# A change to a kernel

A Trainium2 kernel in raw Bass. Each change is traced through the code before it is run; then its result is given, and at the end why.

## The inputs

From the reference program:

~~~python
kernel_name = 'mk_hybrid_d2_jaxref_r8_a6b881'
~~~

The reference program's inputs, by name, type and shape:

~~~text
L0_attn_a_x: float32 [2, 1024, 128]
L0_attn_a_Wq: float32 [128, 128]
L0_attn_a_bq: float32 [128]
L0_attn_a_Wk: float32 [128, 128]
L0_attn_a_bk: float32 [128]
L0_attn_a_Wv: float32 [128, 128]
L0_attn_a_bv: float32 [128]
L0_attn_a_Wo: float32 [128, 128]
L0_attn_a_bo: float32 [128]
L0_attn_b_wqk: float32 [128, 128]
L0_attn_b_wov: float32 [128, 128]
L0_ffn_gate_w: float32 [8, 128]
L0_ffn_w1: float32 [8, 128, 128]
L0_ffn_b1: float32 [8, 128]
L0_ffn_w2: float32 [8, 128, 128]
L0_ffn_b2: float32 [8, 128]
L0_ffn_w3: float32 [8, 128, 128]
L0_ffn_b3: float32 [8, 128]
L0_ffn_sw1: float32 [256, 128]
L0_ffn_sw2: float32 [256, 128]
L0_ffn_sw3: float32 [128, 256]
L1_attn_a_Wq: float32 [128, 128]
L1_attn_a_bq: float32 [128]
L1_attn_a_Wk: float32 [128, 128]
L1_attn_a_bk: float32 [128]
L1_attn_a_Wv: float32 [128, 128]
L1_attn_a_bv: float32 [128]
L1_attn_a_Wo: float32 [128, 128]
L1_attn_a_bo: float32 [128]
L1_attn_a_pos_emb: float32 [1, 8, 125]
L1_attn_b_qA: float32 [4, 4, 4]
L1_attn_b_qS: float32 [4, 32, 32]
L1_attn_b_qb: float32 [128]
L1_attn_b_kA: float32 [4, 4, 4]
L1_attn_b_kS: float32 [4, 32, 32]
L1_attn_b_kb: float32 [128]
L1_attn_b_vA: float32 [4, 4, 4]
L1_attn_b_vS: float32 [4, 32, 32]
L1_attn_b_vb: float32 [128]
L1_attn_b_oA: float32 [4, 4, 4]
L1_attn_b_oS: float32 [4, 32, 32]
L1_attn_b_ob: float32 [128]
L1_attn_b_g1: float32 [128]
L1_attn_b_b1: float32 [128]
L1_attn_b_g2: float32 [128]
L1_attn_b_b2: float32 [128]
L1_ffn_Wqkv: float32 [6, 128, 3072]
L1_ffn_q_scale: float32 [6, 64]
L1_ffn_k_scale: float32 [6, 64]
L1_ffn_Wo: float32 [6, 1024, 128]
L1_ffn_ln_g: float32 [6, 128]
L1_ffn_ln_b: float32 [6, 128]
L1_ffn_W1: float32 [6, 128, 682]
L1_ffn_b1: float32 [6, 682]
L1_ffn_W2: float32 [6, 341, 128]
L1_ffn_b2: float32 [6, 128]
~~~

## The kernel

This version passes the check below. Parts that the changes do not touch are left out, as marked.

~~~python
from contextlib import ExitStack
import numpy as np
import concourse.bass as bass
from concourse import mybir
F32 = mybir.dt.float32
BF16 = mybir.dt.bfloat16
ALU = mybir.AluOpType
ACT = mybir.ActivationFunctionType
AX = mybir.AxisListType.X
P = 128
B, L, D = 2, 1024, 128
NT = B * L // P
TB = L // P
NG = NT // 4
EPS = 1e-5
NEG = -3.0e38
FAR = -1.0e25
A_WIN, A_H, A_DH = 64, 16, 8
E_N, I_SH = 8, 256
H, DH = 16, 8
DEPTH, LH, LD, LW = 6, 16, 64, 32
INNER = LH * LD
HID = int(D * 4 * 2 / 3)
HCH = [128, 128, HID - 256]
HALF = LD // 2
def over(ap, axis, shape):
    return ap.unsqueeze(axis).to_broadcast(shape)
class Chain:
    def __init__(self, engine, sem):
        self.engine, self.sem, self.n = engine, sem, 0
    def step(self, instruction):
        self.n += 1
        instruction.then_inc(self.sem, 1)
    def wait(self):
        self.engine.wait_ge(self.sem, self.n)
def build(nc, t, out):
    ctx = ExitStack()
    with ctx:
        te, ve, ac, gp, sp = nc.tensor, nc.vector, nc.scalar, nc.gpsimd, nc.sync
        every = []
        def signals(names):
            made = [ctx.enter_context(nc.semaphore(n)) for n in names.split()]
            every.extend(made)
            return made
# ... lines 45 to 48 left out
        V, G = Chain(ve, dve_own), Chain(gp, pool_own)
        PS = ctx.enter_context(nc.psum_tensor("PS", [P, 8, 512], F32))
        def flat(a, b):
            return PS[:, a:b, :].rearrange("p a b -> p (a b)")
        X = sb("X", P, NT, D)
        ident = sb("ident", P, P)
# ... lines 55 to 71 left out
        def load(*pairs):
            for dst, src in pairs:
                sp.dma_start(dst, src).then_inc(loaded, 16)
            sp.wait_ge(loaded, 16 * len(pairs))
# ... lines 76 to 88 left out
        def norm_root(g):
            gp.wait_ge(var_out, g + 1)
            gp.tensor_tensor(rstd[:, g % 2, :], rstd[:, g % 2, :], minus_half[:, 0:4], ALU.pow).then_inc(rstd_out)
        def norm_apply(g, src, xn, turned=True, affine=None):
# ... lines 93 to 128 left out
        qk_mm, v_mm, sc_mm, p_turn, pv_mm, o_turn, o_mm = signals("a_qk_mm a_v_mm a_sc_mm a_p_turn a_pv_mm a_o_turn a_o_mm")
        kT_out, qT_out, exp_out, pT_out, oT_out = signals("a_kT_out a_qT_out a_exp_out a_pT_out a_oT_out")
        km_out, vc_out, sub_out, o_out, add_out, bias_out = signals(
            "a_km_out a_vc_out a_sub_out a_o_out a_add_out a_bias_out")
        def window_attention():
            with ExitStack() as own:
                def sl(name, *shape):
                    return own.enter_context(nc.sbuf_tensor("a_" + name, list(shape), F32))
                W_K, VR = A_WIN + P, 4
                wq, wk, wv, wo = (sl(n, P, D) for n in ("wq", "wk", "wv", "wo"))
# ... lines 139 to 144 left out
                vc = sl("vc", P, VR, 2, A_H, A_DH + 1)
# ... lines 146 to 150 left out
                G.wait()
# ... lines 152 to 155 left out
                sp.wait_ge(loaded, 16 * 11)
                fence()
                def xw(i, a, b):
# ... lines 159 to 174 stand in the diff
                        te.matmul(PS[:, 0, P:P + W_K], wk[:, :], xw(i, 0, W_K), start=True, stop=True).then_inc(qk_mm)
                    def scores(i, k):
                        par = i % 2
                        te.wait_ge(qT_out, i + 1)
# ... lines 179 to 181 left out
                        for c in range(2):
                            for g in (2 * k, 2 * k + 1):
                                rows = slice(32 * g, 32 * g + 32)
                                m = te.matmul(PS[A_WIN * c:A_WIN * (c + 1), 4 + g, :], qT[rows, par, A_WIN * c:A_WIN * (c + 1)],
                                              kTm[rows, par, :, A_WIN * c:A_WIN * c + P], start=True, stop=True)
                        m.then_inc(sc_mm)
                    def turn(i, n):
# ... lines 189 to 217 stand in the diff
                    te.wait_ge(xT_out, NG)
# ... lines 219 to 244 stand in the diff
                        if i >= 1:
                            ac.wait_ge(km_out, i)
                        ac.activation(kT[:, :], PS[:, 0, P:P + W_K], ACT.Identity, bias=bk[:, 0:1]).then_inc(kT_out)
                        if i >= 2:
                            ac.wait_ge(sc_mm, 2 * (i - 1))
                        ac.activation(qT[:, i % 2, :], PS[:, 0, 0:P], ACT.Identity, bias=bq[:, 0:1]).then_inc(qT_out)
                    def exponent(i, k):
                        sh = S[:, i % 2, 8 * k:8 * k + 8, :]
                        ac.wait_ge(sub_out, 2 * i + k + 1)
                        ac.activation(sh, sh, ACT.Exp, scale=float(A_DH) ** -0.5).then_inc(exp_out)
                    def turned(i, n):
                        ac.wait_ge(p_turn, 4 * i + n + 1)
                        if i >= 2:
                            ac.wait_ge(pv_mm, i - 1)
                        ac.copy(pT[:, i % 2, 4 * n:4 * n + 4, :].rearrange("p a b -> p (a b)"), PS[:, 2 + n % 2, :]).then_inc(pT_out)
                    for g in range(NG):
# ... lines 261 to 287 stand in the diff
                        banks = PS[:, 4 + 2 * k:6 + 2 * k, :].rearrange("p b (h k) -> p (b h) k", k=P)
                        m8 = mx[:, 8 * k:8 * k + 8]
                        ve.wait_ge(sc_mm, 2 * i + k + 1)
                        if i % TB == 0:
                            V.step(ve.tensor_scalar(banks[0:A_WIN, :, 0:A_WIN], banks[0:A_WIN, :, 0:A_WIN], NEG, None, ALU.add))
                            V.wait()
                        V.step(ve.tensor_reduce(m8, banks, AX, ALU.max))
                        V.wait()
                        if i >= 2:
# ... lines 297 to 303 stand in the diff
                        if i >= 1:
                            ve.wait_ge(o_turn, i)
                        ve.tensor_tensor(o[:, :].rearrange("p (h d) -> p h d", h=A_H), got[:, :, 0:A_DH],
                                         over(rs[:, :], 2, [P, A_H, A_DH]), ALU.mult).then_inc(o_out)
                    def residual(i):
                        ve.wait_ge(o_mm, i + 1)
                        ve.wait_ge(bias_out, 1)
                        ve.tensor_tensor(X[:, i, :], PS[:, 3, 0:D], X[:, i, :], ALU.add).then_inc(add_out)
                    norm_stats(0, X)
                    for g in range(NG):
                        if g < NG - 1:
                            norm_stats(g + 1, X)
# ... lines 316 to 328 stand in the diff
                            values_copy(i + 2)
                def pool():
                    for g in range(NG):
                        norm_root(g)
                    for i in range(NT):
# ... lines 334 to 337 left out
                        gp.tensor_tensor(kTm[:, par, :, :], over(kT[:, :], 1, [P, 4, W_K]),
                                         over(headmask[:, :], 2, [P, 4, W_K]), ALU.mult).then_inc(km_out)
                        if i == 1:
                            gp.wait_ge(xn_out, NG)
                            gp.tensor_tensor(X[:, :, :], X[:, :, :], over(bo[:, :], 1, [P, NT, D]), ALU.add).then_inc(bias_out)
                pe()
                act()
                dve()
# ... lines 346 to 360 stand in the diff
                sw3 = sl("sw3", P, 2, D)
                lower = sl("lower", P, E_N, E_N)
                sc = sl("sc", P, NT, E_N)
                mask = sl("mask", P, NT, E_N)
# ... lines 365 to 376 stand in the diff
                     (sw12[:, :], t["f_sw12T"]), (sw3[:, :, :], t["f_sw3T"].rearrange("(c p) d -> p c d", p=P)),
                     (lower[:, :, :].rearrange("p a b -> p (a b)"), row("f_lower", E_N * E_N)))
                fence()
                def xt(i):
# ... lines 381 to 400 stand in the diff
                        te.matmul(PS[:, 4, :], xt(i), sw12[:, :], start=True, stop=True).then_inc(up_mm)
                    def down(i):
                        for n, bank in ((0, 7), (1, 5)):
                            te.wait_ge(hT_out, 2 * i + n + 1)
                            if i >= 1 and n == 0:
                                te.wait_ge(y_out, 2 * i - 1)
# ... lines 407 to 417 stand in the diff
                        m.then_inc(z_mm)
# ... lines 419 to 439 stand in the diff
                    ac.wait_ge(scores_out, 1)
# ... lines 441 to 466 stand in the diff
                        ve.wait_ge(sc_exp, 1)
                        V.step(ve.tensor_reduce(r1[:, :], sc[:, :, :], AX, ALU.add))
                        V.wait()
                        V.step(ve.reciprocal(r1[:, :], r1[:, :]))
# ... lines 471 to 476 stand in the diff
                        ve.tensor_tensor(gt4, rival, own_s, ALU.is_gt)
                        V.step(ve.tensor_tensor(eq4, rival, own_s, ALU.is_equal))
                        V.wait()
                        V.step(ve.tensor_tensor(eq[:, :, :], eq[:, :, :],
                                                over(lower[:, :, :].rearrange("p a b -> p (a b)"), 1, [P, NT, E_N * E_N]), ALU.mult))
                        V.wait()
                        V.step(ve.tensor_tensor(gt[:, :, :], gt[:, :, :], eq[:, :, :], ALU.add))
# ... lines 484 to 543 stand in the diff
                pool()
                fence()
        q_mm, xv_mm, s_mm, s_turn, out_mm = signals("b_q_mm b_xv_mm b_s_mm b_s_turn b_out_mm")
        exp1_out, pT1_out, QT_out, XV_out, S_out, nmx_out, rs_out, oadd_out = signals(
            "b_exp_out b_pT_out b_QT_out b_XV_out b_S_out b_nmx_out b_rs_out b_add_out")
        def causal_attention():
            with ExitStack() as own:
                def sl(name, *shape):
                    return own.enter_context(nc.sbuf_tensor("b_" + name, list(shape), F32))
# ... lines 553 to 560 left out
                def pe():
                    def scores(i):
                        bank = 2 * (i % 2)
                        if i >= 2:
                            te.wait_ge(S_out, i - 1)
                        for n in range(2):
                            at = A_WIN + (i // TB) * L + n * 512
                            m = te.matmul(PS[:, bank + n, :], QT[:, i * P:(i + 1) * P], XNT[:, at:at + 512], start=True, stop=True)
                        m.then_inc(s_mm)
                    def values(i):
# ... lines 571 to 587 left out
                    for g in range(NG):
# ... lines 589 to 595 left out
                        for j in range(4):
                            at = A_WIN + (4 * g + j) * P
# ... lines 598 to 606 left out
                def act():
                    def exponent(i):
                        par = i % 2
                        ac.wait_ge(nmx_out, i + 1)
                        if i >= 2:
                            ac.wait_ge(rs_out, i - 1)
                        ac.activation(S[:, par, :], S[:, par, :], ACT.Exp, bias=nmx[:, par:par + 1],
                                      accum_out=sm[:, par:par + 1]).then_inc(exp1_out)
# ... lines 615 to 625 left out
                def dve():
                    def scores(i):
# ... lines 628 to 658 left out
                def pool():
                    for g in range(NG):
                        norm_root(g)
# ... lines 662 to 675 left out
                def sl(name, *shape):
                    return own.enter_context(nc.sbuf_tensor("c_" + name, list(shape), F32))
# ... lines 678 to 767 left out
                def pool():
                    for g in range(NG):
                        norm_root(g)
# ... lines 771 to 809 left out
        def linear_attention():
            f, S4 = 4, D // 4
            with ExitStack() as own:
                def sl(name, *shape):
                    return own.enter_context(nc.sbuf_tensor("d_" + name, list(shape), F32))
# ... lines 815 to 904 left out
                def dve_attend():
                    at = np.float32(np.pi / 2) * np.arange(1, B + 1, dtype=np.float32) / np.float32(B)
# ... lines 907 to 961 left out
        sq_out, V_out, r_copy, e_out, wT_out, ov_out, ot_out, ln_out, y0_out = signals(
            "l_sq_out l_V_out l_r_copy l_exp_out l_wT_out l_O_out l_oT_out l_ln_out l_y0_out")
        rq_out, rk_out, ssr_out, ss_out, rn_out, ms_out, rsum_out, y_add = signals(
# ... lines 965 to 970 left out
        NL, FG = NT * DEPTH, NG * DEPTH
        def local_stack(tag):
            with ExitStack() as own:
                def sl(name, *shape, dtype=F32):
                    return own.enter_context(nc.sbuf_tensor(tag + name, list(shape), dtype))
# ... lines 976 to 980 left out
                w2 = sl("w2", P, 2, 3, D)
                b1 = sl("b1", P, 2, 2, 3)
# ... lines 983 to 985 left out
                mask = sl("mask", P, 2, 2 * LW, dtype=BF16)
                ident_b = sl("ident_b", P, P, dtype=BF16)
                sq = sl("sq", P, 2, INNER)
                ssq, y0, itm = (sl(n, P, 2 * LH) for n in ("ssq", "y0", "itm"))
# ... lines 990 to 999 left out
                sm, rs = sl("sm", P, 2 * 8), sl("rs", P, 2 * 8)
                O, oT = sl("O", P, 8, 2, LD), sl("oT", P, 8, P)
# ... lines 1002 to 1014 stand in the diff
                UP = (0, 4, 2)
                def phase(s, k):
                    g, r = divmod(s - k, 4)
                    return g if r == 0 and 0 <= g < FG else None
                def past(s, k):
                    return max(0, min(FG, (s - k) // 4 + 1))
                def at_ge(engine, sem, value):
                    if value > 0:
                        engine.wait_ge(sem, value)
# ... lines 1024 to 1027 left out
                def pe():
# ... lines 1029 to 1032 left out
                    def scores(n):
# ... lines 1034 to 1073 left out
                    def project_v(n):
                        te.wait_ge(rq_out, min(n + 3, NL))
                        for r in range(2):
                            wv = weights(n, 2 * INNER, 3 * INNER).rearrange("p (c r d) -> p r c d", r=2, d=LD)[:, r, :, :]
# ... lines 1078 to 1085 left out
                    def values(n):
# ... lines 1087 to 1112 left out
                    def output(n):
                        te.wait_ge(ot_out, 2 * n + 2)
                        te.wait_ge(ms_out, 2 * min(n + 2, NL))
                        at_ge(te, y_add, n)
                        for c in range(8):
                            m = te.matmul(PS[:, 5, 0:D], oT[:, c, :], wo[:, layer(n) % 2, c, :], start=(c == 0), stop=(c == 7))
                        m.then_inc(out_pr)
# ... lines 1120 to 1124 left out
                    def up(s, g, c):
                        l, n, bank = g // NG, HCH[c], UP[c]
# ... lines 1127 to 1136 left out
                    def down(s, g):
                        te.wait_ge(h_out, 3 * g + 3)
                        te.wait_ge(ms_out, 2 * min(s + 1, NL))
                        for j in range(4):
                            for c, n in enumerate((P, P, HCH[2] + 1)):
                                m = te.matmul(PS[:, 4, j * D:(j + 1) * D], hT[0:n, c, j * P:(j + 1) * P], w2[0:n, g // NG % 2, c, :],
                                              start=(c == 0), stop=(c == 2))
                        m.then_inc(f_down)
# ... lines 1145 to 1150 left out
                    for s in range(-2, 4 * FG + 8):
                        widened, narrowed, turned = phase(s, 6), phase(s, 7), phase(s, 8)
# ... lines 1153 to 1182 left out
                def act():
# ... lines 1184 to 1199 left out
                    def squares(n, c):
                        at_ge(ac, ssr_out, 2 * n + c - 1 if n else 0)
                        for b in range(2):
                            ac.wait_ge((q_pr, k_pr)[c], 2 * n + b + 1)
                            ac.activation(sq[:, c, b * 512:(b + 1) * 512], PS[:, 2 * c + b, :], ACT.Square).then_inc(sq_out)
                    def values_out(n):
                        ac.wait_ge(val_mm, n + 1)
                        at_ge(ac, ot_turn, 2 * n)
                        for r in range(2):
                            ac.copy(O[:, :, r, :], PS[:, 6 + r, :].rearrange("p (c d) -> p c d", d=LD)).then_inc(ov_out)
# ... lines 1210 to 1218 left out
                    def turned(n, c):
                        for b in range(2):
                            ac.wait_ge(r_turn, 4 * n + (0 if c else 2) + b + 1)
                            at_ge(ac, sim_mm, n)
                            if c and n % 2:
                                at_ge(ac, halo_out, (n - 1) // 2)
                            lo = slot(n)
                            dst = kT[:, 4 * b:4 * b + 4, lo:lo + P] if c else qT[:, 4 * b:4 * b + 4, :]
                            ac.copy(dst, PS[:, 2 * c + b, :].rearrange("p (c q) -> p c q", c=4)).then_inc(r_copy)
                    def copy_x(count, g):
# ... lines 1229 to 1233 left out
                        ac.copy(XST[64:, g * 512 + 1:g * 512 + 1 + n], PS[64:, 4, 0:n]).then_inc(XST_out)
# ... lines 1235 to 1240 left out
                    def copy_norm(g):
# ... lines 1242 to 1245 left out
                        ac.activation(xnT[:, :], PS[:, 4, :], ACT.Identity, scale=lng[:, l % 2, :], bias=lnb[:, l % 2, :]).then_inc(nT_out)
                    def gelu(g, c):
                        n, at = HCH[c], 3 * g + c
                        ac.wait_ge(f_up, at + 1)
                        at_ge(ac, h_out, at - 1)
                        ac.activation(gl[0:n, at % 2, :], PS[0:n, UP[c], :], ACT.Gelu, bias=b1[0:n, g // NG % 2, 1, c:c + 1]).then_inc(gelu_out)
                    ac.preload_act_table_set("natural_log_exp_and_others")
                    for g in range(NG):
# ... lines 1254 to 1272 stand in the diff
                        if 1 <= s <= NL:
                            output_turned(s - 1)
                        if widened is not None:
                            copy_norm(widened)
                        if xT is not None and xT < FG - NG:
# ... lines 1278 to 1287 left out
                def dve():
                    def softmax(n):
# ... lines 1290 to 1296 left out
                        ve.tensor_tensor(Pm[:, n % 2, :, 0, :], banks[0], over(mx[:, 0, :], 2, [P, 8, 2 * LW]), ALU.subtract).then_inc(ms_out)
                        V.wait()
                        ve.tensor_tensor(Pm[:, n % 2, :, 1, :], banks[1], over(mx[:, 1, :], 2, [P, 8, 2 * LW]), ALU.subtract).then_inc(ms_out)
                    def rotate(n, c):
# ... lines 1301 to 1307 left out
                        for b in range(2):
                            ve.wait_ge(sq_out, 4 * n + 2 * c + b + 1)
# ... lines 1310 to 1317 left out
                    def sums(n):
                        ve.wait_ge(e_out, 2 * n + 2)
                        V.wait()
                        V.step(ve.tensor_reduce(sm[:, :], Pm[:, n % 2, :, :, :].rearrange("p c r k -> p (c r) k"), AX, ALU.add))
                        V.wait()
# ... lines 1323 to 1335 stand in the diff
                        if l:
                            ve.wait_ge(x_turn, NG * l + i // 4 + 1)
                        else:
                            ve.wait_ge(x_turn, i // 4 + 1)
                        ve.tensor_tensor(Y[:, i, :], PS[:, 5, 0:D], Y[:, i, :], ALU.add).then_inc(y_add)
                    def statistics(g):
                        ve.wait_ge(shifted, 64 * (g // 2 + 1) + 48 * ((g + 1) // 2))
                        V.wait()
# ... lines 1344 to 1347 left out
                        V.wait()
# ... lines 1349 to 1351 left out
                        V.wait()
                        ve.tensor_tensor(fneg[:, :], zero[:, :], fmv[:, :, 0], ALU.subtract)
                        ve.tensor_tensor(frs[:, :], fmv[:, :, 1], eps[:, :], ALU.add).then_inc(fvar_out)
                    def middle(g):
                        ve.wait_ge(froot_out, g + 1)
                        at_ge(ve, xnorm_out, g)
                        ve.tensor_tensor(fmid[:, :], fneg[:, :], frs[:, :], ALU.mult).then_inc(fmid_out)
                    def gate(g, c):
                        n, at = HCH[c], 3 * g + c
                        ve.wait_ge(gelu_out, at + 1)
# ... lines 1362 to 1377 left out
                    for s in range(-2, 4 * FG + 8):
                        widened, narrowed, measured = phase(s, 6), phase(s, 7), phase(s, 5)
# ... lines 1380 to 1575 left out
    scale = ((half + f(0.4 * LD)) / f(1.4 * LD))[None, :] ** power[:, None]
    scale = np.concatenate([scale, scale], -1)
# ... lines 1578 to 1598 left out
        for part in "ASb":
# ... lines 1600 to 1623 left out
~~~

## The check

Each version is built for the chip and then run in the instruction-level simulator with its race detector on. The run must end, and the outputs must be finite and agree with the reference within bounds. A version can fail by a data race, a semaphore race, a deadlock, NaN or inf, wrong values, a read of memory that it has not written, or a refusal by the build. The simulator fills memory that was never written with NaN and refuses most reads of bytes that still belong to an earlier tile.

## Change 1, to the kernel above

~~~diff
--- before.py
+++ after.py
@@ -159,16 +159,16 @@
                     return XNT[:, i * P + a:i * P + b]
                 def pe():
                     def project_v(i):
-                        if i >= 4:
-                            te.wait_ge(o_out, i - 3)
                         if i >= 1:
                             te.wait_ge(vc_out, i)
+                        if i >= 3:
+                            te.wait_ge(pT_out, 4 * (i - 3) + 3)
                         for c in range(2):
-                            m = te.matmul(PS[:, 1, c * P:(c + 1) * P], xw(i, A_WIN * c, A_WIN * c + P), wv[:, :], start=True, stop=True)
+                            m = te.matmul(PS[:, 2, c * P:(c + 1) * P], xw(i, A_WIN * c, A_WIN * c + P), wv[:, :], start=True, stop=True)
                         m.then_inc(v_mm)
                     def project_qk(i):
-                        if i >= 4:
-                            te.wait_ge(oT_out, i - 3)
+                        if i >= 5:
+                            te.wait_ge(oT_out, i - 4)
                         if i >= 1:
                             te.wait_ge(qT_out, i)
                         te.matmul(PS[:, 0, 0:P], wq[:, :], xw(i, A_WIN, W_K), start=True, stop=True)
@@ -189,29 +189,34 @@
                         te.wait_ge(exp_out, 2 * i + n // 2 + 1)
                         if 4 * i + n >= 2:
                             te.wait_ge(pT_out, 4 * i + n - 1)
-                        if i >= 2 and n == 1:
-                            te.wait_ge(add_out, i - 1)
+                        if n == 0:
+                            te.wait_ge(vc_out, min(i + 3, NT))
+                        if i >= 3 and n == 1:
+                            te.wait_ge(add_out, i - 2)
                         for h in range(4):
                             m = te.transpose(PS[:, 2 + n % 2, h * P:(h + 1) * P], S[:, i % 2, 4 * n + h, :], ident[:, :])
                         m.then_inc(p_turn)
-                    def values(i):
-                        te.wait_ge(vc_out, min(i + 4, NT))
-                        te.wait_ge(pT_out, 4 * i + 4)
-                        if i >= 1:
+                    def values(i, n):
+                        te.wait_ge(vc_out, i + 1)
+                        te.wait_ge(pT_out, 4 * i + n + 1)
+                        if i >= 1 and n == 0:
                             te.wait_ge(o_out, i)
-                        for h in range(A_H):
+                        for h in range(4 * n, 4 * n + 4):
                             for c in range(2):
-                                m = te.matmul(PS[A_WIN * c:A_WIN * (c + 1), 1, 2 * P + h * (A_DH + 1):2 * P + (h + 1) * (A_DH + 1)],
+                                m = te.matmul(PS[A_WIN * c:A_WIN * (c + 1), 1, h * (A_DH + 1):(h + 1) * (A_DH + 1)],
                                               pT[:, i % 2, h, A_WIN * c:A_WIN * (c + 1)], vc[:, i % VR, c, h, :],
                                               start=True, stop=True)
-                        m.then_inc(pv_mm)
+                        if n == 3:
+                            m.then_inc(pv_mm)
                     def turn_o(i):
                         te.wait_ge(o_out, i + 1)
-                        te.wait_ge(qT_out, min(i + 4, NT))
+                        te.wait_ge(qT_out, min(i + 5, NT))
                         te.transpose(PS[:, 0, 0:P], o[:, :], ident[:, :]).then_inc(o_turn)
                     def output(i):
                         te.wait_ge(oT_out, i + 1)
-                        te.wait_ge(pT_out, 4 * min(i + 2, NT))
+                        te.wait_ge(pT_out, 4 * min(i + 3, NT))
+                        if i >= 1:
+                            te.wait_ge(add_out, i)
                         te.matmul(PS[:, 3, 0:D], oT[:, :], wo[:, :], start=True, stop=True).then_inc(o_mm)
                     for g in range(NG):
                         norm_turn(g, xn4[:, g % 2, :, :])
@@ -219,26 +224,36 @@
                     for i in range(2):
                         project_qk(i)
                         project_v(i)
-                    for i in range(NT + 3):
+                    for i in range(NT + 4):
+                        turned, valued, out = 1 <= i <= NT, 2 <= i < NT + 2, 3 <= i < NT + 3
                         if i < NT:
                             scores(i, 0)
-                        if i >= 3:
-                            output(i - 3)
-                        if 2 <= i < NT + 2:
-                            values(i - 2)
-                        if 1 <= i <= NT:
+                        if i >= 4:
+                            output(i - 4)
+                        if turned:
                             turn(i - 1, 0)
+                        if valued:
+                            values(i - 2, 0)
+                        if out:
+                            turn_o(i - 3)
+                        if turned:
                             turn(i - 1, 1)
+                        if valued:
+                            values(i - 2, 1)
                         if i < NT:
                             scores(i, 1)
-                        if 1 <= i <= NT:
+                        if turned:
                             turn(i - 1, 2)
+                        if valued:
+                            values(i - 2, 2)
+                        if i + 2 < NT:
+                            project_qk(i + 2)
+                        if turned:
                             turn(i - 1, 3)
-                        if 2 <= i < NT + 2:
-                            turn_o(i - 2)
+                        if valued:
+                            values(i - 2, 3)
                         if i + 2 < NT:
                             project_v(i + 2)
-                            project_qk(i + 2)
                 def act():
                     def project(i):
                         ac.wait_ge(qk_mm, i + 1)
@@ -261,27 +276,33 @@
                         norm_copy(g, kept_T(g))
                     for i in range(2):
                         project(i)
-                    for i in range(NT + 2):
-                        for k in range(2):
-                            if i < NT:
-                                exponent(i, k)
-                            if 1 <= i <= NT:
-                                turned(i - 1, 2 * k)
-                                turned(i - 1, 2 * k + 1)
-                        if i >= 2:
-                            ac.wait_ge(o_turn, i - 1)
-                            if i >= 3:
-                                ac.wait_ge(o_mm, i - 2)
+                    for i in range(NT + 3):
+                        if 1 <= i <= NT:
+                            turned(i - 1, 0)
+                        if i >= 3:
+                            ac.wait_ge(o_turn, i - 2)
+                            if i >= 4:
+                                ac.wait_ge(o_mm, i - 3)
                             ac.copy(oT[:, :], PS[:, 0, 0:P]).then_inc(oT_out)
+                        if 1 <= i <= NT:
+                            turned(i - 1, 1)
+                        if i < NT:
+                            exponent(i, 0)
+                        if 1 <= i <= NT:
+                            turned(i - 1, 2)
                         if i + 2 < NT:
                             project(i + 2)
+                        if 1 <= i <= NT:
+                            turned(i - 1, 3)
+                        if i < NT:
+                            exponent(i, 1)
                 def dve():
                     def values_copy(i):
                         ve.wait_ge(v_mm, i + 1)
                         if i >= VR:
                             ve.wait_ge(pv_mm, i - VR + 1)
                         for c in range(2):
-                            m = ve.tensor_tensor(vc[:, i % VR, c, :, 0:A_DH], PS[:, 1, c * P:(c + 1) * P].rearrange("p (h d) -> p h d", h=A_H),
+                            m = ve.tensor_tensor(vc[:, i % VR, c, :, 0:A_DH], PS[:, 2, c * P:(c + 1) * P].rearrange("p (h d) -> p h d", h=A_H),
                                                  bv[:, :].rearrange("p (h d) -> p h d", h=A_H), ALU.add)
                         m.then_inc(vc_out)
                     def softmax(i, k):
@@ -297,7 +318,7 @@
                             ve.wait_ge(p_turn, 4 * (i - 1))
                         ve.tensor_tensor(S[:, i % 2, 8 * k:8 * k + 8, :], banks, over(m8, 2, [P, 8, P]), ALU.subtract).then_inc(sub_out)
                     def divide(i):
-                        got = PS[:, 1, 2 * P:2 * P + A_H * (A_DH + 1)].rearrange("p (h d) -> p h d", h=A_H)
+                        got = PS[:, 1, 0:A_H * (A_DH + 1)].rearrange("p (h d) -> p h d", h=A_H)
                         ve.wait_ge(pv_mm, i + 1)
                         V.step(ve.reciprocal(rs[:, :], got[:, :, A_DH]))
                         V.wait()
@@ -316,13 +337,13 @@
                         norm_apply(g, X, xn4[:, g % 2, :, :])
                     for i in range(2):
                         values_copy(i)
-                    for i in range(NT + 3):
+                    for i in range(NT + 4):
+                        if 3 <= i < NT + 3:
+                            divide(i - 3)
                         if i < NT:
                             softmax(i, 0)
-                        if i >= 3:
-                            residual(i - 3)
-                        if 2 <= i < NT + 2:
-                            divide(i - 2)
+                        if i >= 4:
+                            residual(i - 4)
                         if i < NT:
                             softmax(i, 1)
                         if i + 2 < NT:
@@ -346,15 +367,16 @@
                 pool()
                 fence()
         gate_mm, up_mm, h_turn, y_mm, sg_turn, z_mm = signals("f_gate_mm f_up_mm f_h_turn f_y_mm f_sg_turn f_z_mm")
-        sc_exp, silu_out, sgs_out, hT_out, sT_out = signals("f_sc_exp f_silu_out f_sgs_out f_hT_out f_sT_out")
-        gate_out, scores_out, hin_out, x3_out, sg_out, y_out, x3_used, zadd_out, x3m_out = signals(
-            "f_gate_out f_scores_out f_hin_out f_x3_out f_sg_out f_y_out f_x3_used f_zadd_out f_x3m_out")
+        sc_exp, silu_out, sgs_out, hT_out, sT_out, x3_out = signals("f_sc_exp f_silu_out f_sgs_out f_hT_out f_sT_out f_x3_out")
+        gate_out, scores_out, mask_out, hin_out, sg_out, y_out, y3_out, zadd_out = signals(
+            "f_gate_out f_scores_out f_mask_out f_hin_out f_sg_out f_y_out f_y3_out f_zadd_out")
+        x3m_out, tree_out = signals("f_x3m_out f_tree_out")
         def mixture(tag):
             with ExitStack() as own:
                 def sl(name, *shape):
                     return own.enter_context(nc.sbuf_tensor(tag + name, list(shape), F32))
                 gate = sl("gate", P, E_N)
-                w13 = sl("w13", P, E_N, 2, D)
+                w13 = sl("w13", P, 2, E_N, D)
                 w2 = sl("w2", P, E_N, D)
                 b1, b2, b3 = (sl(n, P, E_N, D) for n in ("b1", "b2", "b3"))
                 sw12 = sl("sw12", P, 2 * I_SH)
@@ -365,12 +387,12 @@
                 r1 = sl("r1", P, NT)
                 gt, eq = sl("gt", P, NT, E_N * E_N), sl("eq", P, NT, E_N * E_N)
                 hin, x3 = sl("hin", P, 2, E_N, D), sl("x3", P, 2, E_N, D)
-                hT, y8 = sl("hT", P, E_N, D), sl("y8", P, E_N, D)
-                sg, sT, y1 = sl("sg", P, I_SH), sl("sT", P, I_SH), sl("y1", P, D)
+                hT, y8 = sl("hT", P, E_N, D), sl("y8", P, 2, E_N, D)
+                sg, sT = sl("sg", P, I_SH), sl("sT", P, I_SH)
                 def spread(name):
                     return t[name].rearrange("e d -> (e d)").rearrange("(a n) -> a n", a=1).to_broadcast([P, E_N * D])
-                load((gate[:, :], t["f_gateT"]), (w13[:, :, 0, :], t["f_w1T"].rearrange("e d h -> d e h")),
-                     (w13[:, :, 1, :], t["f_w3T"].rearrange("e d h -> d e h")), (w2[:, :, :], t["f_w2T"].rearrange("e h d -> h e d")),
+                load((gate[:, :], t["f_gateT"]), (w13[:, 0, :, :], t["f_w1T"].rearrange("e d h -> d e h")),
+                     (w13[:, 1, :, :], t["f_w3T"].rearrange("e d h -> d e h")), (w2[:, :, :], t["f_w2T"].rearrange("e h d -> h e d")),
                      (b1[:, :, :].rearrange("p e d -> p (e d)"), spread("f_b1")),
                      (b2[:, :, :].rearrange("p e d -> p (e d)"), spread("f_b2")),
                      (b3[:, :, :].rearrange("p e d -> p (e d)"), spread("f_b3")),
@@ -381,20 +403,22 @@
                     return XNT[:, A_WIN + i * P:A_WIN + (i + 1) * P]
                 def pe():
                     def turn(i):
-                        for n in range(2):
-                            te.wait_ge(silu_out, 4 * i + 2 * n + 2)
-                            if i >= 1 and n == 0:
+                        for n, bank in ((0, 6), (1, 5)):
+                            te.wait_ge(silu_out, 2 * i + n + 1)
+                            if i >= 1 and n == 1:
                                 te.wait_ge(y_out, 2 * i)
                             elif i >= 1:
-                                te.wait_ge(hT_out, 2 * i)
+                                te.wait_ge(hT_out, 2 * i - 1)
                             for e in range(4 * n, 4 * n + 4):
-                                m = te.transpose(PS[:, 5 + n, (e % 4) * P:(e % 4 + 1) * P], hin[:, i % 2, e, :], ident[:, :])
+                                m = te.transpose(PS[:, bank, (e % 4) * P:(e % 4 + 1) * P], hin[:, i % 2, e, :], ident[:, :])
                             m.then_inc(h_turn)
                     def up(i):
                         for n in range(4):
-                            if i >= 1:
-                                te.wait_ge(x3_out, 4 * (i - 1) + n + 1)
-                            te.matmul(PS[:, n, :], xt(i), w13[:, 2 * n:2 * n + 2, :, :].rearrange("p e k h -> p (e k h)"),
+                            if i >= 1 and n < 2:
+                                te.wait_ge(hin_out, 2 * (i - 1) + n + 1)
+                            elif i >= 1:
+                                te.wait_ge(x3_out, 2 * (i - 1) + n - 1)
+                            te.matmul(PS[:, n, :], xt(i), w13[:, n // 2, 4 * (n % 2):4 * (n % 2) + 4, :].rearrange("p e h -> p (e h)"),
                                       start=True, stop=True).then_inc(up_mm)
                         if i >= 1:
                             te.wait_ge(zadd_out, i)
@@ -407,11 +431,12 @@
                             for e in range(4 * n, 4 * n + 4):
                                 m = te.matmul(PS[:, bank, (e % 4) * D:(e % 4 + 1) * D], hT[:, e, :], w2[:, e, :], start=True, stop=True)
                             m.then_inc(y_mm)
-                    def shared(i):
+                    def shared_turn(i):
                         te.wait_ge(sg_out, i + 1)
                         for j in range(2):
                             m = te.transpose(PS[:, 4, j * P:(j + 1) * P], sg[:, j * P:(j + 1) * P], ident[:, :])
                         m.then_inc(sg_turn)
+                    def shared_down(i):
                         te.wait_ge(sT_out, i + 1)
                         for j in range(2):
                             m = te.matmul(PS[:, 4, I_SH:I_SH + D], sT[:, j * P:(j + 1) * P], sw3[:, j, :], start=(j == 0), stop=(j == 1))
@@ -419,21 +444,20 @@
                     for g in range(NG):
                         norm_turn(g, xn4[:, g % 2, :, :])
                         te.wait_ge(xT_out, g + 1)
-                        if g >= 2:
-                            te.wait_ge(gate_out, g - 1)
                         for j in range(4):
-                            m = te.matmul(PS[:, 1 + g % 2, j * E_N:(j + 1) * E_N], xt(4 * g + j), gate[:, :], start=True, stop=True)
+                            m = te.matmul(PS[:, 1 + g, j * E_N:(j + 1) * E_N], xt(4 * g + j), gate[:, :], start=True, stop=True)
                         m.then_inc(gate_mm)
                     te.wait_ge(gate_out, NG)
                     for i in range(NT + 1):
                         if i:
                             turn(i - 1)
+                            shared_down(i - 1)
                         if i < NT:
                             up(i)
                         if i:
                             down(i - 1)
                         if i < NT:
-                            shared(i)
+                            shared_turn(i)
                 def act():
                     for g in range(NG):
                         norm_copy(g, kept_T(g))
@@ -441,26 +465,36 @@
                     ac.activation(sc[:, :, :], sc[:, :, :], ACT.Exp).then_inc(sc_exp)
                     for i in range(NT + 1):
                         if i:
-                            for n in range(2):
+                            for n, bank in ((0, 6), (1, 5)):
                                 ac.wait_ge(h_turn, 2 * (i - 1) + n + 1)
                                 if i >= 2:
-                                    ac.wait_ge(y_mm, 2 * (i - 1))
-                                ac.copy(hT[:, 4 * n:4 * n + 4, :].rearrange("p a b -> p (a b)"), PS[:, 5 + n, :]).then_inc(hT_out)
+                                    ac.wait_ge(y_mm, 2 * (i - 2) + n + 1)
+                                ac.copy(hT[:, 4 * n:4 * n + 4, :].rearrange("p a b -> p (a b)"), PS[:, bank, :]).then_inc(hT_out)
                         if i < NT:
-                            for k in range(4):
-                                h = hin[:, i % 2, 2 * k:2 * k + 2, :]
-                                ac.wait_ge(hin_out, 4 * i + k + 1)
+                            for n in range(2):
+                                h = hin[:, i % 2, 4 * n:4 * n + 4, :]
+                                ac.wait_ge(hin_out, 2 * i + n + 1)
                                 ac.activation(h, h, ACT.Silu).then_inc(silu_out)
                             ac.wait_ge(up_mm, 5 * i + 5)
                             if i >= 1:
                                 ac.wait_ge(sg_turn, i)
                             ac.activation(sg[:, :], PS[:, 4, 0:I_SH], ACT.Silu).then_inc(sgs_out)
+                            if i >= 2:
+                                ac.wait_ge(y3_out, i - 1)
+                            if i == 0:
+                                ac.wait_ge(mask_out, 1)
+                            for n in range(2):
+                                for e in range(4 * n, 4 * n + 4):
+                                    m = ac.activation(x3[:, i % 2, e, :], PS[:, 2 + n, (e % 4) * D:(e % 4 + 1) * D], ACT.Copy, scale=sc[:, i, e:e + 1])
+                                m.then_inc(x3_out)
                             ac.wait_ge(sg_turn, i + 1)
+                            if i >= 1:
+                                ac.wait_ge(z_mm, i)
                             ac.copy(sT[:, :], PS[:, 4, 0:I_SH]).then_inc(sT_out)
                 def dve():
-                    def choose():
-                        all3, four = [P, NT, E_N], [P, NT, E_N, E_N]
-                        ve.wait_ge(gate_out, NG)
+                    all3, four = [P, NT, E_N], [P, NT, E_N, E_N]
+                    def scores():
+                        V.wait()
                         V.step(ve.tensor_reduce(r1[:, :], sc[:, :, :], AX, ALU.max))
                         V.wait()
                         ve.tensor_tensor(sc[:, :, :], sc[:, :, :], over(r1[:, :], 2, all3), ALU.subtract).then_inc(scores_out)
@@ -471,6 +505,7 @@
                         V.wait()
                         V.step(ve.tensor_tensor(sc[:, :, :], sc[:, :, :], over(r1[:, :], 2, all3), ALU.mult))
                         V.wait()
+                    def choose():
                         gt4 = gt[:, :, :].rearrange("p t (a b) -> p t a b", a=E_N)
                         eq4 = eq[:, :, :].rearrange("p t (a b) -> p t a b", a=E_N)
                         rival, own_s = over(sc[:, :, :], 2, four), over(sc[:, :, :], 3, four)
@@ -484,60 +519,69 @@
                         V.wait()
                         V.step(ve.tensor_reduce(mask[:, :, :], gt4, AX, ALU.add))
                         V.wait()
-                        V.step(ve.tensor_scalar(mask[:, :, :], mask[:, :, :], 1.5, None, ALU.is_lt))
-                        V.wait()
+                        ve.tensor_scalar(mask[:, :, :], mask[:, :, :], 1.5, None, ALU.is_lt).then_inc(mask_out)
                     def up(i):
-                        par = i % 2
                         if i >= 2:
                             ve.wait_ge(h_turn, 2 * (i - 1))
-                        for e in range(E_N):
-                            if e % 2 == 0:
-                                ve.wait_ge(up_mm, 5 * i + e // 2 + 1)
-                            at = (e % 2) * 256
-                            m = ve.scalar_tensor_tensor(hin[:, par, e, :], PS[:, e // 2, at:at + D], sc[:, i, e:e + 1], b1[:, e, :],
-                                                        ALU.mult, ALU.add)
-                            x = ve.scalar_tensor_tensor(x3[:, par, e, :], PS[:, e // 2, at + D:at + 2 * D], sc[:, i, e:e + 1], b3[:, e, :],
-                                                        ALU.mult, ALU.add)
-                            if e % 2:
-                                m.then_inc(hin_out)
-                                x.then_inc(x3_out)
+                        for n in range(2):
+                            ve.wait_ge(up_mm, 5 * i + n + 1)
+                            for e in range(4 * n, 4 * n + 4):
+                                m = ve.scalar_tensor_tensor(hin[:, i % 2, e, :], PS[:, n, (e % 4) * D:(e % 4 + 1) * D], sc[:, i, e:e + 1], b1[:, e, :],
+                                                            ALU.mult, ALU.add)
+                            m.then_inc(hin_out)
+                    def gated(i):
                         ve.wait_ge(sgs_out, i + 1)
                         ve.tensor_tensor(sg[:, :], sg[:, :], PS[:, 4, I_SH:], ALU.mult).then_inc(sg_out)
                     def down(i):
+                        y = y8[:, i % 2, :, :]
+                        if i >= 2:
+                            ve.wait_ge(tree_out, i - 1)
                         for n, bank in ((0, 7), (1, 5)):
                             ve.wait_ge(y_mm, 2 * i + n + 1)
-                            ve.tensor_tensor(y8[:, 4 * n:4 * n + 4, :], PS[:, bank, :].rearrange("p (e d) -> p e d", e=4),
+                            ve.tensor_tensor(y[:, 4 * n:4 * n + 4, :], PS[:, bank, :].rearrange("p (e d) -> p e d", e=4),
                                              b2[:, 4 * n:4 * n + 4, :], ALU.add).then_inc(y_out)
                         ve.wait_ge(x3m_out, i + 1)
                         ve.wait_ge(y_out, 2 * i + 2)
-                        ve.tensor_tensor(y8[:, :, :], y8[:, :, :], x3[:, i % 2, :, :], ALU.mult).then_inc(x3_used)
-                        ve.wait_ge(x3_used, i + 1)
-                        V.step(ve.tensor_reduce(y1[:, :], y8[:, :, :].rearrange("p e d -> p d e"), AX, ALU.add))
-                        V.wait()
-                        ve.wait_ge(zadd_out, i + 1)
-                        V.step(ve.tensor_tensor(X[:, i, :], X[:, i, :], y1[:, :], ALU.add))
+                        ve.tensor_tensor(y, y, x3[:, i % 2, :, :], ALU.mult).then_inc(y3_out)
                     norm_stats(0, X)
                     for g in range(NG):
                         if g < NG - 1:
                             norm_stats(g + 1, X)
                         norm_apply(g, X, xn4[:, g % 2, :, :])
+                    for g in range(NG):
                         ve.wait_ge(gate_mm, g + 1)
-                        ve.tensor_copy(sc[:, 4 * g:4 * g + 4, :], PS[:, 1 + g % 2, 0:4 * E_N].rearrange("p (j e) -> p j e", j=4)).then_inc(gate_out)
-                    choose()
+                        ve.tensor_copy(sc[:, 4 * g:4 * g + 4, :], PS[:, 1 + g, 0:4 * E_N].rearrange("p (j e) -> p j e", j=4)).then_inc(gate_out)
+                    ve.wait_ge(gate_out, NG)
+                    scores()
+                    for i in range(NT + 1):
+                        if i:
+                            ve.wait_ge(z_mm, i)
+                            ve.tensor_tensor(X[:, i - 1, :], PS[:, 4, I_SH:I_SH + D], X[:, i - 1, :], ALU.add).then_inc(zadd_out)
+                        if i < NT:
+                            up(i)
+                            gated(i)
+                        if i == 0:
+                            choose()
+                        if i:
+                            down(i - 1)
+                def pool():
+                    for g in range(NG):
+                        norm_root(g)
                     for i in range(NT + 1):
                         if i < NT:
-                            up(i)
+                            x = x3[:, i % 2, :, :]
+                            gp.wait_ge(x3_out, 2 * i + 2)
+                            G.step(gp.tensor_tensor(x, x, b3[:, :, :], ALU.add))
+                            G.wait()
+                            gp.tensor_tensor(x, x, over(mask[:, i, :], 2, [P, E_N, D]), ALU.mult).then_inc(x3m_out)
                         if i:
-                            down(i - 1)
-                        if i < NT:
-                            ve.wait_ge(z_mm, i + 1)
-                            ve.tensor_tensor(X[:, i, :], PS[:, 4, I_SH:I_SH + D], X[:, i, :], ALU.add).then_inc(zadd_out)
-                def pool():
-                    for g in range(NG):
-                        norm_root(g)
-                    for i in range(NT):
-                        gp.wait_ge(x3_out, 4 * i + 4)
-                        gp.tensor_tensor(x3[:, i % 2, :, :], x3[:, i % 2, :, :], over(mask[:, i, :], 2, [P, E_N, D]), ALU.mult).then_inc(x3m_out)
+                            y = y8[:, (i - 1) % 2, :, :]
+                            gp.wait_ge(y3_out, i)
+                            for n in (4, 2, 1):
+                                G.step(gp.tensor_tensor(y[:, 0:n, :], y[:, 0:n, :], y[:, n:2 * n, :], ALU.add))
+                                G.wait()
+                            gp.wait_ge(zadd_out, i)
+                            gp.tensor_tensor(X[:, i - 1, :], X[:, i - 1, :], y[:, 0, :], ALU.add).then_inc(tree_out)
                 pe()
                 act()
                 dve()
@@ -1002,13 +1046,14 @@
                 xsh, xnorm = sl("xsh", P, 2, 4, D), xn4[:, 0, :, :]
                 xnT = xn4[:, 1, :, :].rearrange("p j d -> p (j d)")
                 fst, fmv, frs, fmid, fneg = sl("fst", P, 4, 6), sl("fmv", P, 4, 2), sl("frs", P, 4), sl("fmid", P, 4), sl("fneg", P, 4)
-                tiny, zero, eps = sl("tiny", P, 2 * LH), sl("zero", P, 4), sl("eps", P, 4)
+                sums2 = sl("sums2", P, 2 * LH, 2)
+                zero, eps = sl("zero", P, 4), sl("eps", P, 4)
                 gl, hT = xT4, sl("hT", P, 3, 512)
                 load((mask[:, :, :], t["l_mask"]), (ident_b[:, :], t["ident_b"]))
                 for part in (XST[64:, :], xsh[0:1, :, :, :], kT[:, :, 0:LW], Vt[:, :, :]):
                     G.step(gp.memset(part, 0.0))
                     G.wait()
-                for part, value in ((hT[64:, 2, :], 1.0), (tiny[:, :], 1e-24), (zero[:, :], 0.0), (eps[:, :], EPS)):
+                for part, value in ((hT[64:, 2, :], 1.0), (sums2[:, :, :], 1e-24), (zero[:, :], 0.0), (eps[:, :], EPS)):
                     G.step(gp.memset(part, value))
                     G.wait()
                 fence()
@@ -1254,19 +1299,24 @@
                         copy_x(g, g)
                     for s in range(-2, 4 * FG + 8):
                         widened, xT = phase(s, 6), phase(s, 8)
+                        narrowed = phase(s, 7) is not None
+                        if narrowed and s + 2 < NL:
+                            squares(s + 2, 0)
                         if 0 <= s + 1 < NL:
                             first_roots(s + 1)
                         if 1 <= s <= NL:
                             weights_turned(s - 1)
-                        if s + 2 < NL:
+                        if not narrowed and s + 2 < NL:
                             squares(s + 2, 0)
                         if widened is not None:
                             normalise(widened)
                         if s + 2 < NL:
                             squares(s + 2, 1)
+                        if narrowed and 1 <= s <= NL:
+                            values_out(s - 1)
                         if 0 <= s < NL:
                             exponents(s)
-                        if 1 <= s <= NL:
+                        if not narrowed and 1 <= s <= NL:
                             values_out(s - 1)
                         if 0 <= s < NL:
                             copy_v(s)
@@ -1323,13 +1373,13 @@
                         at_ge(ve, pn_out, n)
                         ve.reciprocal(rs[:, :], sm[:, :]).then_inc(rsum_out)
                     def square_sums(n):
+                        for c in range(2):
+                            ve.wait_ge(sq_out, 4 * n + 2 * c + 2)
+                            ve.tensor_reduce(sums2[:, c * LH:(c + 1) * LH, 0], sq[:, c, :].rearrange("p (h d) -> p h d", d=LD), AX, ALU.add).then_inc(ssr_out)
+                        ve.wait_ge(ssr_out, 2 * n + 2)
                         if n:
                             ve.wait_ge(rn_out, n)
-                        for c in range(2):
-                            ve.wait_ge(sq_out, 4 * n + 2 * c + 2)
-                            ve.tensor_reduce(ssq[:, c * LH:(c + 1) * LH], sq[:, c, :].rearrange("p (h d) -> p h d", d=LD), AX, ALU.add).then_inc(ssr_out)
-                        ve.wait_ge(ssr_out, 2 * n + 2)
-                        ve.tensor_tensor(ssq[:, :], ssq[:, :], tiny[:, :], ALU.max).then_inc(ss_out)
+                        ve.tensor_reduce(ssq[:, :], sums2[:, :, :], AX, ALU.max).then_inc(ss_out)
                     def output_add(n):
                         l, i = layer(n), n % NT
                         ve.wait_ge(out_pr, n + 1)
~~~

### Trace

1. The diff, hunk by hunk.
 - Window `pe`: V projection moves from bank 1 to bank 2; P·V output moves to bank 1 columns 0:144; `values` is split into four parts; waits on `pT_out`, `oT_out`, `vc_out`, `add_out`, `qT_out` are re-indexed.
 - Window loops in `pe`, `act`, `dve`: one more stage of delay for `turn_o`/`output`/`divide`/`residual`.
 - Mixture: `w13` is re-laid by kind; x3 goes to ScalarE with `scale=sc`; b3 and the sum tree go to Pool; `y8` doubles; `y1` goes; new semaphores `mask_out`, `y3_out`, `tree_out`.
 - Local stack: `tiny` becomes `sums2` (128×32×2); ScalarE order changes; `square_sums` uses a max reduce.

2. Window bank 2. `project_v(i+2)` in trip i follows `turn(i-1,3)`. Bank 2 holds turns n=0,2. For i'=i+2 it waits `pT_out >= 4(i'-3)+3 = 4(i-1)+3`, so turn(i-1,2) is copied out. `values_copy(i')` releases through `vc_out`; the next turn there, `turn(i,0)` in trip i+1, waits `vc_out >= min(i+3,NT)`, so tile i+2 is copied. Is the start right? `turn(0,0)` waits `vc_out>=3`; project_v(2) is issued at trip 0, needs vc_out>=2, no pT wait (i'=2). Bank 2 then has had no turn. The norm turns use unseen banks, but xT_out NG is awaited. This closes.

3. Bank 3: turns n=1,3, and `output`. `output(i-4)` in trip i waits `pT_out >= 4*min(i-2,16)`, so turn(i-3,3) is done; the last turn issued is turn(i-2,3) in trip i-1. With j=i-4, min(j+3)=i-1: 4(i-1) means turn(i-2,3) is copied. `turn(i-1,1)` waits `add_out >= i-1-2 = i-3`, so residual(i-4) is finished. It closes for i=4: add_out>=1.

4. Bank 0: `project_qk(i+2)` after `turn_o(i-3)` in trip i. It waits `oT_out >= i+2-4 = i-2`, covering turn_o(i-3). `turn_o(i-3)` waits `qT_out >= min(i+2,16)`: project(i+1), issued in trip i-1. kT is copied before qT on in-order ScalarE, so bank 0 is clear. For i=2, i'=4 needs no wait, as turn_o starts at i=3.

5. Bank 1: PV columns 0:144. `values(i-2,0)` in trip i waits `o_out >= i-2`, so divide(i-3) is done, and `m` of part 3 carries `pv_mm`. DVE does divide(i-3) first in trip i, needing pv_mm i-2, from values(i-3,3) in trip i-1. Good. The read of `o` by turn_o(i-3) waits o_out>=i-2; divide's write waits `o_turn >= i-3`, which turn_o(i-4) supplies in trip i-1.

6. Could the window deadlock? Trip i: PE scores(i,0) needs km, qT and presumably sub_out of an earlier tile. ScalarE: turned(i-1,0) needs p_turn of turn(i-1,0), which needs exp_out 2(i-1)+1 (ScalarE trip i-1) and vc_out i+2 (DVE trip i-1 copies tile i+1, count i+2). Good. oT copy needs o_turn i-2, from turn_o(i-3) before turn(i-1,1). turn(i-1,1) needs pT of the previous tile's n=3 and add_out i-3 (residual(i-4), DVE trip i, after softmax(i,0)). softmax(i,0) needs scores(i,0), issued first, and p_turn 4(i-1): the old tile. residual(i-4) needs o_mm from output(i-4), issued second, needing oT_out i-3 from the previous trip. exponent(i,0) needs sub_out, then project(i+2) needs project_qk(i+2) after values(i-2,2). That needs oT_out i-2, already copied, and sc_mm 2(i+1) for qT: scores(i,1) precedes. softmax(i,1) needs scores(i,1), issued before turn 2. values_copy(i+2) follows project_v(i+2), needing pT 4(i-1)+3; ScalarE turned(i-1,2) precedes project. pT reuse: turned(i-1,n) waits pv_mm i-2, i.e. values(i-3). values(i-2) in trip i reads the other parity. No cycle.
 Tail: trip NT+3=19 outputs tile 15; ScalarE trip 18 copies oT(15). PE turn_o(15) at trip 18; DVE divide(15) at 18, residual(15) at 19. The counts fit. `output` also waits add_out i, harmlessly.

7. Mixture gate: banks 1+g, g 0..3: banks 1 to 4. Norm turns use unseen banks; the old kernel used 1 and 2, and now 3 and 4 are touched too. norm_turn's bank is on left-out lines. In the window kernel norms share with whatever; the local stack uses bank 4 for its own turn. Bank 4 written by matmul at g=3 is the only one after all; bank 3 at g=2 precedes norm_turn(3). Gate groups all start=True with stop=True, so clearing of has_written does no harm; the copies of sc now run after all norm work. If norm_turn used banks 3 or 4, the gate value might be overwritten; the old code put gate in 1 and 2 with norm in others. Printed lines do not decide it.

8. up: bank 0,1 hold w1 for experts 0-3, 4-7; banks 2,3 hold w3. Slice `w13[:, n//2, 4(n%2):+4]` gives 512 columns. Reuse of 0,1 waits hin_out 2(i-1)+n+1; 2,3 wait x3_out 2(i-1)+1 and +2. Bank 4 waits zadd_out i, after DVE adds z(i-1). Reads of bank 4 columns by ScalarE and DVE are ordered by sgs_out→sg_out; sg_turn by sg_out. shared_down writes bank 4 after sT_out; DVE reads after z_mm. The conflict of ScalarE x3 with DVE concerns banks 2,3 only against 0,1.

9. Bank 5 and 6: turn(i) n=0 bank 6, n=1 bank 5. Bank 5 holds down's n=1 output, drained by y_out 2i. Bank 6 waits hT_out 2i-1. down n=1 writes bank 5 after hT_out 2i+2. hT half n overwritten after y_mm 2(i-2)+n+1 in loop terms: tile i-1 waits for tile i-2's matmul n. Correct.

10. Activation scale: x3 = Copy(PS·sc). Sign of sc readiness: `scores()` ends in V.wait on DVE; ScalarE waits `mask_out` at i=0, which follows on DVE. Does ScalarE stall deadlock? At i=0 ScalarE waits sgs first, then mask_out; DVE does up(0), gated(0) (needs sgs_out 1, before), choose. Fine. mask is read by Pool after x3_out, transitively after mask_out. choose's gt buffer is DVE only.
 x3 slot reuse: y3_out i-1 means DVE down(i-2) read it. y3_out for tile i-2 comes at DVE trip i-1, needing x3m_out i-1. Fine.

11. hin: Silu in place; DVE up waits h_turn 2(i-1), i.e. tile i-2 turned. sg: DVE rewrites sg after sgs_out; ScalarE waits sg_turn i. DVE trip i: z_mm i needs shared_down(i-1) on PE trip i, after turn(i-1) needing silu_out 2i and y_out 2(i-1), given by DVE down(i-2) in trip i-1. ScalarE sT(i-1) in trip i-1 needs sg_turn(i), PE end of trip i-1. up(i) on PE needs zadd i. DVE then up(i). ScalarE trip i: hT copies, Silu, good. PE down(i-1) needs y_out 2(i-1)-1, done.
 No cycle: Pool trip i: x3 i, then tree i-1 needing y3_out i from DVE trip i, which needs x3m_out i (Pool trip i-1). DVE down(i-2)-style tree_out waits: tile i-1 needs tree_out i-2, Pool trip i-2+1. Fine.

12. Is X guarded? DVE adds z into X[:,i-1], zadd_out i, then Pool waits it and adds y. b3 and tree adds on Pool are separated by `G.wait()`. The tree's n=4 add is in place over disjoint halves. The multiply by mask carries x3m_out. The mask tile broadcasts P×8×128. Tail: trip NT completes all; `fence()` follows.

13. Is the bias right? Before, x3=(PS·sc+b3)·mask; now the same. ScalarE Copy takes a per-partition scale pointer, which the Trainium skill says ACTIVATE allows.

14. Space: y8 grows 4 KiB, y1 loses 512 B. The total cannot be formed from printed lines.

15. Local: `sums2[...,0]` written, `[...,1]` keeps 1e-24; max over the pair equals the clamp. Write of sums2 for tile n against its own previous read: same DVE queue, and the previous `ss_out` reduce is ordered only if something awaits it. The removed early `rn_out` wait came before the reduces; now it follows. The first reduce(n) waits sq_out 4n+2; squares(n,0) on ScalarE waits `ssr_out` 2n-1, only the reduces. So is the ss_out(n-1) read of sums2 finished before reduce(n) writes? DVE does other work between, with `V.wait()` in `sums` and `statistics`. The `V.step` reduce in `sums` comes after that read on DVE, so the `V.wait()` behind it covers the read from trip 0 on. In the first trips, before `sums` runs, the waits on ss_out sit on left-out lines. This closes.

16. ScalarE reorder: when narrowed, squares(s+2,0) precedes first_roots(s+1), and values_out(s-1) precedes exponents(s). squares(s+2,0) needs q_pr of s+2 and ssr_out 2(s+2)-1, i.e. the first reduce... 2n+0-1: both but one of tile s+1. DVE square_sums(s+1) now issues its reduces before the rn_out wait, and that wait, for s+1, needs first_roots(s), not first_roots(s+1). PE's q_pr(s+2) might wait on left-out items. values_out needs val_mm s and ot_turn 2(s-1); val_mm needs wT_out from weights_turned(s-1), earlier on ScalarE. Nothing printed forms a cycle.

17. The riskiest new access is the turn into bank 2 after `project_v`, closed by `te.wait_ge(vc_out, min(i + 3, NT))`. The gate banks and the stack's left-out PE lines remain unproven. The forecast is a pass.

Verdict before the run: it passes the check (chance of passing: 77 in 100).

### Result

The version passed the check.

## Why change 1 passed

A near version failed with a data race:

~~~text
PsumBankConflict: PSUM bank conflict (core 0): PE WRITE(PS) and the earlier DVE READ(PS) both use PSUM bank 3, partitions 0-31, and nothing orders them: the earlier instruction is DVE instruction #196 and engine PE is only synchronized with DVE instructions through #195.
Prior Instruction I-2392 : DVE TensorTensor wait:S[a_bias_out]>=1 out=[dt.float32@X_set+1664:[[2048, 128], [1, 128]]] in=[dt.float32@PS_set+1536:[[4096, 128], [1, 128]], dt.float32@X_set+1664:[[2048, 128], [1, 128]]] op=AluOpType.add  update:S[a_add_out]++1
[cut]
~~~

From that version to this one:

~~~diff
--- before.py
+++ after.py
@@ -216,4 +216,6 @@
                         te.wait_ge(oT_out, i + 1)
                         te.wait_ge(pT_out, 4 * min(i + 3, NT))
+                        if i >= 1:
+                            te.wait_ge(add_out, i)
                         te.matmul(PS[:, 3, 0:D], oT[:, :], wo[:, :], start=True, stop=True).then_inc(o_mm)
                     for g in range(NG):
~~~

The riskiest place is PSUM bank 3 in the window kernel's tail. `residual(i)` reads it on VectorE and the next `output` writes it on TensorE.

In the middle trips `turn(i-1, 1)` waits `add_out` for `i - 3`, which covers `residual(i-4)`. The last turn runs in trip 16 and covers `residual(12)`. After it, `output(14)` in trip 18 has only its other waits. `oT_out` of 15 leads back to `o_out` from `divide(14)`, and DVE trip 17 now runs `divide(14)` before `residual(13)`.

The old order was `residual(i - 3)` and then `divide(i - 2)`, so the same chain covered `residual(13)`.

The line that holds it now is `te.wait_ge(add_out, i)` in `output`. Without it, the message names the `residual` read at X+1664, which is 13*128, so tile 13. It says PE is synchronized only through DVE #195 while the read is #196; #195 is likely the end of `divide(14)`.

The message gives the rule: same bank and partitions with nothing ordering the accesses. The Trainium skill's PSUM page agrees, by bank and quadrant.

On a chip. No chip run of this version is shown, and a pass in the simulator leaves that open.

The trace in hindsight. The pass was forecast, but no step saw what the deciding line does.

Step 6 quoted that line and undervalued it: "`output` also waits add_out i, harmlessly". The wait adds no deadlock, but it is not spare: it is the only cover for `residual(13)` against `output(14)`, and likewise for the last output. Step 3 tested middle trips only, and its "`pT_out >= 4*min(i-2,16)`" should be 4*min(i-1,16), as its next sentence has it. Step 11 is false: "Pool trip i-2+1"; `tree_out` of i-2 comes in trip i-2. Step 10's "ScalarE waits sgs first" is false as worded: ScalarE waits `up_mm` there and itself signals `sgs_out`, which DVE awaits; its conclusion stands. Step 17 named bank 2 as riskiest; the near run points to bank 3.

Steps 7, 15 and 16 rested in part on left-out lines (norm banks, `ss_out`, `wT_out`). The pass settles those doubts for the simulator only.

To carry over. When a software pipeline gains a stage or reorders two steps on one engine, run the last trips by hand and check each PSUM bank handover there, since a wait placed in a step that has already ended protects against nothing newer than its count.
